# A change to a kernel

A Trainium2 kernel in raw Bass. Each change is traced through the code before it is run; then its result is given, and at the end why.

## The inputs

From the reference program:

~~~python
kernel_name = 'mk_prb_d1_jaxref_r8_678f8f'
_drawn_inputs = setup_inputs
def setup_inputs(seed: int=0):
    np.random.seed(seed)
    _w = jnp.asarray
    def _L0_attn_setup():
        import jax, jax.numpy as jnp
        import numpy as np
        B, T, H = (4, 512, 256)
        G_EPS = 0.5
        LN_EPS = 1e-05
        INIT_STD = 0.02
        def _g_log(x):
            return jnp.where(x >= 0, jnp.log(jax.nn.relu(x) + G_EPS), -jax.nn.softplus(-x))
        key = jax.random.key(seed)
        ks = jax.random.split(key, 4)
        return {'hidden_states': jax.random.normal(ks[0], (B, T, H), jnp.float32), 'W_z': jax.random.normal(ks[1], (H, H), jnp.float32) * INIT_STD, 'b_z': jnp.zeros((H,), jnp.float32), 'W_h': jax.random.normal(ks[2], (H, H), jnp.float32) * INIT_STD, 'b_h': jnp.zeros((H,), jnp.float32), 'ln_w': jnp.ones((H,), jnp.float32), 'ln_b': jnp.zeros((H,), jnp.float32), 'h0': jax.random.normal(ks[3], (H,), jnp.float32) * INIT_STD}
    _L0_attn_in = _L0_attn_setup()
    def _L0_ffn_setup():
        import jax, jax.numpy as jnp
        import numpy as np
        NUM_EXPERTS = 8
        TOP_K = 2
        HIDDEN = 256
        FFN = 704
        BATCH, SEQ = (2, 128)
        key = jax.random.key(seed)
        ks = jax.random.split(key, 5)
        scale = 0.02
        hidden_states = jax.random.normal(ks[0], (BATCH, SEQ, HIDDEN), dtype=jnp.float32)
        w_gate = jax.random.normal(ks[1], (NUM_EXPERTS, HIDDEN), dtype=jnp.float32) * scale
        w1 = jax.random.normal(ks[2], (NUM_EXPERTS, FFN, HIDDEN), dtype=jnp.float32) * scale
        w2 = jax.random.normal(ks[3], (NUM_EXPERTS, HIDDEN, FFN), dtype=jnp.float32) * scale
        w3 = jax.random.normal(ks[4], (NUM_EXPERTS, FFN, HIDDEN), dtype=jnp.float32) * scale
        return {'hidden_states': hidden_states, 'w_gate': w_gate, 'w1': w1, 'w2': w2, 'w3': w3}
    _L0_ffn_in = _L0_ffn_setup()
    _d = {'L0_attn_hidden_states': _L0_attn_in['hidden_states'], 'L0_attn_W_z': _L0_attn_in['W_z'], 'L0_attn_b_z': _L0_attn_in['b_z'], 'L0_attn_W_h': _L0_attn_in['W_h'], 'L0_attn_b_h': _L0_attn_in['b_h'], 'L0_attn_ln_w': _L0_attn_in['ln_w'], 'L0_attn_ln_b': _L0_attn_in['ln_b'], 'L0_attn_h0': _L0_attn_in['h0'], 'L0_ffn_w_gate': _L0_ffn_in['w_gate'], 'L0_ffn_w1': _L0_ffn_in['w1'], 'L0_ffn_w2': _L0_ffn_in['w2'], 'L0_ffn_w3': _L0_ffn_in['w3']}
    _x0 = _d['L0_attn_hidden_states']
    _d['L0_attn_hidden_states'] = jax.random.normal(jax.random.fold_in(jax.random.key(seed), 1), (2, 1024, 256), dtype=_x0.dtype)
    del _x0
    return _d
def setup_inputs(seed=0):
    import zlib
    import numpy as np
    out = dict(_drawn_inputs(seed))
    spreads = {'L0_attn_b_z': (0.0, 1.18),
     'L0_attn_b_h': (0.0, 0.939),
     'L0_attn_ln_w': (1.0, 0.2),
     'L0_attn_ln_b': (0.0, 0.389)}
    factors = {'L0_attn_h0': 64.0,
     'L0_ffn_w_gate': 6.286,
     'L0_ffn_w1': 5.52,
     'L0_ffn_w2': 5.451,
     'L0_ffn_w3': 5.452,
     'L0_attn_W_h': 6.592}
    for name, (base, spread) in spreads.items():
        noise = np.random.default_rng([zlib.crc32(name.encode()), seed]).standard_normal(out[name].shape)
        drawn = base * np.exp(spread * noise) if base else spread * noise
        out[name] = jnp.asarray(drawn.astype(out[name].dtype))
    for name, factor in factors.items():
        out[name] = (out[name] * factor).astype(out[name].dtype)
    return out
~~~

## The kernel

This version passes the check below. Parts that the changes do not touch are left out, as marked.

~~~python
import concourse.bass as bass
from concourse import mybir
from contextlib import ExitStack
P = 128
B, T, D = 2, 1024, 256
NTOK = B * T
NT = NTOK // P
Q = D // P
E, F = 8, 704
NTILES = (2 * NTOK + E * (P - 1)) // P
ORDER = (0, 2, 1, 3)
AT = (0, 0, 1, 2)
DEEP = 4
NCOL = -(-NTILES // DEEP) * DEEP + DEEP
LOOP = 4
SURE = 2 * NTOK // P + 1
FULL = F // P
HC = FULL + 1
TAIL = F - FULL * P
W13 = Q * 2 * F
WMAIN = W13 + FULL * D
WALL = WMAIN + D
LOADS = 5 * 16
PARTS_OF_H = 4
PIECES = 4
WP = WALL // PIECES
SMALL = [("wg", Q * E), ("bias", 2 * Q), ("h0", Q), ("wzh", Q * 2 * D), ("ln", 2 * D)]
FIRST = Q * E + 3 * Q
CH = 512
NCH = NTOK // CH
LN_EPS = 1e-5
NSTAT = B * (T + 1) * D
XD = D + 2
PARTS = [(0, 256), (256, 512), (512, F)]
SPLIT = 512
WARM = 96
FILL = 8
LAST_FILL = 12
BIG = 3.0e38
def build_program(nc, x, small, w_main, w_tail, out, xn_dram):
    fp32, f32r, i32 = mybir.dt.float32, mybir.dt.float32r, mybir.dt.int32
    u32, bf16 = mybir.dt.uint32, mybir.dt.bfloat16
    ALU, ACT, AX = mybir.AluOpType, mybir.ActivationFunctionType, mybir.AxisListType
    ds = bass.ds
    ctx = ExitStack()
    with ctx:
        def sb(name, shape, dt=fp32):
            return ctx.enter_context(nc.sbuf_tensor(name, shape, dt))
        def sem(name):
            return ctx.enter_context(nc.semaphore(name))
# ... lines 51 to 54 left out
        M = xnT_M[:, :].rearrange("p (g t) -> p g t", g=4)
        U = sb("U", [P, 2 * NTOK])
        Ug = U[:, :].rearrange("p (g t) -> p g t", g=4)
        A = sb("A", [P, 2 * NTOK])
# ... lines 59 to 64 left out
        def grid(v):
            return v.rearrange("p (q n) -> p q n", q=Q)
        def chunk_of(v, c):
            return grid(v[:, :])[:, :, c * CH:(c + 1) * CH]
        nns = [grid(tmp[:, 2 + c, :]) for c in range(NCH)]
        l2s = [grid(tmp[:, c, :]) for c in range(2)] + nns[2:]
        g_h = tflat[:, 0:F]
# ... lines 72 to 76 left out
        xT = sb("xT", [P, 2, 2, D], f32r)
        onehot_tile = hT[:, :, :].rearrange("p a n -> p (a n)")[:, 0:2 * NT * NCOL]
        onehot_pos = xT[:, :, :, :].rearrange("p a b n -> p a (b n)")
        work = sb("work", [P, DEEP * (XD + D)])
# ... lines 81 to 93 left out
        nmean = sb("nmean", [P, NT])
        ident = sb("ident", [P, P])
        tri = sb("tri", [P, P])
        ones = sb("ones", [P, P])
# ... lines 98 to 104 left out
        w12 = sb("w12", [P, 2, NT])
        first_pick = sb("first_pick", [P, NCOL])
        wrow = sb("wrow", [P, NCOL + 1])
        slot_i = sb("slot_i", [P, 3, 2 * NT], i32)
        scol = sb("scol", [P, 1], u32)
        gidx = sb("gidx", [P, NCOL], u32)
        sidx = sb("sidx", [P, NCOL], u32)
        eid = sb("eid", [P, NCOL], i32)
        tiles = sb("tiles", [P, 1], i32)
        plan_col = sb("plan_col", [P, 2])
        tiles_whole = sb("tiles_whole", [P, 1], i32)
        plan = sb("plan", [P, NCOL + 1], i32)
        u0 = sb("u0", [P, 4])
        u0t = sb("u0t", [P, 6, Q])
        gst = sb("gst", [P, 8, 6])
        gs = sb("gs", [P, 16])
        st3 = sb("st3", [P, 2, 6])
        mv3 = sb("mv3", [P, 2, 2])
        std = sb("std", [P, NT])
        at = [0]
        def ut(cols):
            at[0] += cols
            return work[:, at[0] - cols:at[0]]
        logit = ut(NT * E)
        t_a, t_b, hot1, hot2, slots = (ut(NT * E) for _ in range(5))
        tot = ut(E * NT)
        cum = ut(E * NT)
        keep = ut(E * NT)
        m12 = ut(2 * NT)
        idx8 = ut(2 * NT)
        slot_f, pos_f, tile_f, id_f = (ut(2 * NT) for _ in range(4))
        cnt, one8 = (ut(E) for _ in range(2))
        thr = ut(E * NT)
        dtab, dpad, dtok = (ut(NCOL) for _ in range(3))
        pad_row = ut(NCOL)
        hflat = hst[:, :]
        ht_at = [0]
        def pt(cols):
            ht_at[0] += cols
            return hflat[:, ht_at[0] - cols:ht_at[0]]
        cmp8 = pt(NCOL * E)
        ntile, tend, tstart, last = (pt(E) for _ in range(4))
        when = pt(3 * (E - 1))
        plan_f, eid_f = pt(NCOL + 1), pt(NCOL)
        PS = ctx.enter_context(nc.psum_tensor("PS", [P, 8 * 512], fp32))
        up_wide = PS[:, 0:2 * 512].rearrange("p (n m c) -> p n m c", n=2, m=2)
        w1_ps = [up_wide[:, :, 0, :], PS[:, 2 * 512:2 * 512 + F - SPLIT]]
        w3_ps = [up_wide[:, :, 1, :], PS[:, 2 * 512 + F - SPLIT:2 * 512 + 2 * (F - SPLIT)]]
        sls = [sl[:, 0:SPLIT].rearrange("p (n c) -> p n c", n=2), sl[:, SPLIT:F]]
        g_hs = [g_h[:, 0:SPLIT].rearrange("p (n c) -> p n c", n=2), g_h[:, SPLIT:F]]
        hT_ps = PS[:, 3 * 512:3 * 512 + HC * P]
        xT_ps = PS[:, 5 * 512:5 * 512 + D].rearrange("p (q n) -> p q n", q=Q)
        y_ps = PS[:, 6 * 512:6 * 512 + D]
        stat_ps = PS[:, 7 * 512:7 * 512 + 4]
        tr_ps = PS[:, 7 * 512:8 * 512]
        cumh_ps = PS[:, 7 * 512:8 * 512]
        xT0_ps, xT1_ps = (PS[:, b * 512:b * 512 + D].rearrange("p (q n) -> p q n", q=Q) for b in (7, 6))
        k_ps = PS[:, 0:2 * CH]
        yh_ps = PS[:, 2 * CH:4 * CH]
        cum_ps = PS[:, 4 * CH:6 * CH]
        rank_ps = PS[:, 6 * 512:6 * 512 + NT * E]
        tot_ps = PS[:, 6 * 512 + 128:6 * 512 + 128 + NT * E]
        table_ps = PS[:, 6 * 512 + 256:6 * 512 + 256 + NCOL]
        plan_ps = PS[0:1, 7 * 512 + D:7 * 512 + D + 2 * NCOL]
        logit_ps = PS[:, 7 * 512:7 * 512 + NT * E]
        warm_ps = PS[:, 7 * 512 + 256:7 * 512 + 256 + P]
        s_x = [sem(f"x_loaded{g}") for g in range(8)]
        s_small = sem("small_inputs_loaded")
        s_large = sem("projections_loaded")
        s_raw = sem("expert_loaded")
        s_const = sem("constants_made")
        s_pool = sem("pool_steps")
        s_dve = sem("dve_steps")
        s_act = sem("act_steps")
        s_xn = sem("xn_tiles_by_pool_ready")
        s_xo = sem("xn_tiles_by_act_ready")
        s_xnd = sem("xn_stored")
        s_xtr = sem("xn_transposed")
        s_xnT = sem("xnT_ready")
        s_lg = sem("logits_done")
        s_mr = sem("group_scales_ready")
        s_pick = sem("picks_ready")
        s_rank = sem("ranks_done")
        s_pos = sem("onehots_ready")
        s_posu = sem("onehots_used")
        s_idx = sem("tables_ready")
        s_gix = sem("gather_table_ready")
        s_rw = sem("routing_weights_ready")
        s_ws = sem("row_weights_ready")
        s_wl = sem("last_row_weights_ready")
        s_fill = sem("x_copied_to_result")
        s_ab = sem("attention_added")
        s_col = sem("plan_columns_ready")
        s_row = sem("plan_rows_ready")
        s_eid = sem("tile_experts_ready")
        s_ctl = sem("tile_plan_ready")
        s_zin = sem("gap_ready")
        s_zex = sem("gap_exp_done")
        s_u0a = sem("u0_exp_done")
        s_u0b = sem("u0_logs_done")
        s_u0i = sem("u0_inputs_ready")
        s_nb = sem("minus_b_h_ready")
        s_kp = sem("k_projected")
        s_k = sem("k_and_h_projected")
        s_kb = sem("kb_ready")
        s_yr = sem("k_and_h_read")
        s_e = sem("act_chain")
        s_l1 = sem("l1_ready")
        s_l3 = sem("l3_ready")
        s_ex = sem("l2_exp_done")
        s_l2 = sem("l2_ready")
        s_c = sem("c_ready")
        s_cum = sem("cumsum_done")
        s_cumh = sem("half_cumsum_done")
        s_E = sem("cumsum_read")
        s_Eh = sem("half_cumsum_read")
        s_uc = [sem(f"u_chunk_steps{c}") for c in range(4)]
# ... lines 222 to 225 left out
        s_sc = sem("scatter_column_ready")
        s_xt = sem("x_tile_transposed")
        s_xhi = sem("x_hi_ready")
        s_xlo = sem("x_lo_ready")
        s_up = sem("up_done")
# ... lines 231 to 262 left out
        def hold(eng, s, value):
            eng.wait_ge(s, value)
            eng.nop(nofuse=True)
        def tail(eng, tile, end=None, drain=None):
            used = eng.value_load(tiles[0:1, 0:1], min_val=SURE, max_val=NTILES)
            def nest(j):
                with eng.If(used > j):
                    tile((j - 1) // LOOP, (j - 1) % LOOP)
                    if j + 1 < NTILES:
                        nest(j + 1)
                    if drain:
                        drain(j)
                    eng.nop(nofuse=True)
            nest(SURE)
            if end:
                end(used)
        def wslot(e, part, a):
            return wflat[:, ds(e % 2 * (2 * WALL) + (a + part * WALL), WP)]
# ... lines 281 to 299 left out
                def row(w, a, b):
                    return w[ds(e, 1)][:, :, a:b].rearrange("a p n -> (a p) n")
# ... lines 302 to 307 left out
        def _(pool):
            n = [0]
            def step(ins):
                n[0] += 1
                ins.then_inc(s_pool, 1)
                pool.wait_ge(s_pool, n[0])
            pool.memset(ident[:, :], 0.0).then_inc(s_const, 1)
            pool.memset(ones[:, :], 1.0).then_inc(s_const, 1)
            pool.memset(tri[:, :], 1.0).then_inc(s_const, 1)
# ... lines 317 to 319 left out
            pool.wait_ge(s_const, 6)
            pool.affine_select(out=ident[:, :], in_=ident[:, :], compare_op=ALU.not_equal, fill=1.0, base=0,
                               pattern=[[-1, P]], channel_multiplier=1).then_inc(s_const, 1)
            pool.affine_select(out=tri[:, :], in_=tri[:, :], compare_op=ALU.is_gt, fill=0.0, base=0,
# ... lines 324 to 326 left out
            pool.iota(iota_c[:, :], [[1, P]], base=0, channel_multiplier=0,
                      allow_small_or_imprecise_dtypes=True).then_inc(s_const, 1)
            pool.iota(id_f.rearrange("p (k t) -> p k t", k=2), [[NTOK, 2], [P, NT]], base=1, channel_multiplier=1,
                      allow_small_or_imprecise_dtypes=True).then_inc(s_const, 1)
            pool.iota(pad_row, [[0, NCOL]], base=NTOK + 1, channel_multiplier=1,
                      allow_small_or_imprecise_dtypes=True).then_inc(s_const, 1)
            pool.memset(eps[:, :], LN_EPS).then_inc(s_const, 1)
            pool.wait_ge(s_const, 13)
# ... lines 335 to 341 left out
            def gather(j):
                if j >= DEEP:
                    pool.wait_ge(s_xt, j - DEEP + 1)
                    pool.wait_ge(s_ws, j - DEEP + 1)
                k = j % DEEP
                pool.indirect_dma_start(xg[:, k, :], None, xn_dram,
                                        bass.IndirectOffsetOnAxis(gidx[:, j:j + 1], 0)).then_inc(s_gt[k], 16)
            def rows_added(j, parts):
                if j:
                    pool.wait_ge(s_st, 16 * j)
                if j == 0:
                    pool.wait_ge(s_fill, 16)
                if parts:
                    pool.wait_ge(s_ab, 16 * parts)
            def scatter(j, parts):
                rows_added(j, parts)
                pool.wait_ge(s_y, j + 2)
                pool.indirect_dma_start(out, bass.IndirectOffsetOnAxis(sidx[:, j:j + 1], 0),
                                        ysb[:, j % DEEP, :], None, compute_op=ALU.add).then_inc(s_st, 16)
            def add_attention(j, before, parts):
                pool.wait_ge(s_p2, 4 * parts)
                rows_added(j, before)
                for m in range(before, parts):
                    pool.dma_start(out[4 * m * P:4 * (m + 1) * P, :].rearrange("(t p) d -> p t d", p=P),
                                   xn[:, 4 * m:4 * m + 4, :], accum_op=ALU.add).then_inc(s_ab, 16)
            def split_due(before, j):
                done = pool.value_load(plan[0:1, ds(j + 1, 1)], min_val=0, max_val=PIECES * (E - 1))
                with pool.If(before < done):
                    with pool.Fori(before, done) as p:
                        part = pool.snap(p % PIECES * WP)
                        hold(pool, s_hi, p + (PIECES + 1))
                        lo, hi = (wslot(p // PIECES + 1, n, part) for n in (1, 0))
                        pool.tensor_tensor(lo, raw[:, ds(part, WP)], hi.bitcast(fp32), ALU.subtract).then_inc(s_w, 1)
                return done
# ... lines 376 to 400 left out
            def drain(j):
                if j + DEEP < NTILES:
                    pool.wait_ge(s_gt[j % DEEP], 16 * ((j + DEEP) // DEEP + 1))
# ... lines 404 to 417 left out
        def _(act):
# ... lines 419 to 427 left out
            def chain(ins):
                e_steps[0] += 1
                ins.then_inc(s_e, 1)
                act.wait_ge(s_e, e_steps[0])
            def deviations(g):
                act.wait_ge(s_var0, g + 1)
                act.activation(std[:, 4 * g:4 * g + 4], mv[:, 4 * g:4 * g + 4, 1], ACT.Sqrt,
                               bias=eps[:, :]).then_inc(s_std0, 1)
            def normal(g):
                act.wait_ge(s_mr, g + 1)
                t = 4 * g + 1
                act.activation(xn[:, t, :], xn[:, t, :], ACT.Identity, scale=rstd[:, t:t + 1],
                               bias=nmean[:, t:t + 1]).then_inc(s_xo, 1)
            def evacuate(m):
                act.wait_ge(s_xtr, m + 1)
                act.activation(xnT[:, :, 2 * P * m:2 * P * (m + 1)].rearrange("p q (t n) -> p t q n", t=2),
                               PS[:, (4 + m % 2) * 512:(5 + m % 2) * 512].rearrange("p (t q n) -> p t q n", t=2, q=Q),
                               ACT.Copy).then_inc(s_xnT, 1)
            def k_part(c):
                act.wait_ge(s_kp, c + 1)
                for q in range(Q):
                    act.activation(chunk_of(U, c)[:, q, :], k_ps[:, q * CH:(q + 1) * CH], ACT.Identity,
                                   bias=bias_sb[:, 0, q:q + 1]).then_inc(s_kb, 1)
            def k_log(c):
                l1 = chunk_of(A, c)
                act.wait_ge(s_kb, 2 * c + 2)
                chain(act.activation(l1, chunk_of(U, c), ACT.Abs))
                chain(act.activation(l1, l1, ACT.Exp, scale=-1.0))
                act.activation(l1, l1, ACT.Ln, bias=1.0).then_inc(s_l1, 1)
            def h_part(c):
                act.wait_ge(s_k, c + 1)
                for sign, dst, b in ((1.0, chunk_of(xnT_M, c), bias_sb[:, 1, :]), (-1.0, nns[c], nbias[:, :])):
                    for q in range(Q):
                        act.activation(dst[:, q, :], yh_ps[:, q * CH:(q + 1) * CH], ACT.Relu,
                                       scale=sign, bias=b[:, q:q + 1]).then_inc(s_yr, 1)
            def h_log(c):
                act.wait_ge(s_yr, 4 * c + 4)
                act.activation(chunk_of(xnT_M, c), chunk_of(xnT_M, c), ACT.Ln, scale=2.0, bias=1.0).then_inc(s_l3, 1)
            def h_exp(c):
                act.wait_ge(s_yr, 4 * c + 4)
                if c >= 2:
                    act.wait_ge(s_uc[c], 1)
                act.activation(l2s[c], nns[c], ACT.Exp, scale=-1.0).then_inc(s_ex, 1)
            def h_log1p(c):
                act.wait_ge(s_ex, c + 1)
                act.activation(l2s[c], l2s[c], ACT.Ln, bias=1.0).then_inc(s_l2, 1)
# ... lines 474 to 500 left out
            def x_hi(j, slot, src=xT_ps):
                act.wait_ge(s_xt, j + 1)
                act.activation(xT[:, slot, 0, :].rearrange("p (q n) -> p q n", q=Q), src, ACT.Copy).then_inc(s_xhi, 1)
            def row_weight(j):
                k = j % DEEP
                act.wait_ge(s_gt[k], 16 * (j // DEEP + 1))
                act.activation(wrow[:, j:j + 1], xg[:, k, D:D + 1], ACT.Identity, scale=first_pick[:, j:j + 1],
                               bias=xg[:, k, D + 1:D + 2]).then_inc(s_ws, 1)
# ... lines 509 to 524 left out
            def h_hi(j):
                act.wait_ge(s_ht, j + 1)
                act.wait_ge(s_dn, j + 0)
                act.activation(hT[:, 0, :], hT_ps, ACT.Copy).then_inc(s_hhi, 1)
            def silu(j):
                for n in range(2):
                    act.wait_ge(s_up, 2 * j + (n + 1))
                    act.activation(sls[n], w1_ps[n], ACT.Silu).then_inc(s_silu, 1)
            def split_due(before, j):
                done = act.value_load(plan[0:1, ds(j + 1, 1)], min_val=0, max_val=PIECES * (E - 1))
                with act.If(before < done):
                    with act.Fori(before, done) as p:
                        part = act.snap(p % PIECES * WP)
                        hold(act, s_raw, p // PIECES * LOADS + 2 * LOADS)
                        act.activation(wslot(p // PIECES + 1, 0, part), raw[:, ds(part, WP)], ACT.Copy).then_inc(s_hi, 1)
                return done
# ... lines 541 to 547 left out
            def y_copy(j):
                act.wait_ge(s_dn, j + 1)
                act.wait_ge(s_ws, j + 1)
                if j >= DEEP:
                    act.wait_ge(s_st, 16 * (j - DEEP + 1))
                act.activation(ysb[:, j % DEEP, :], y_ps, ACT.Copy, scale=wrow[:, j:j + 1]).then_inc(s_y, 1)
            def decay(r):
                act.wait_ge(s_D, r + 1)
                act.activation(Dg[:, r, :], Dg[:, r, :], ACT.Exp).then_inc(s_De, 1)
            def increment(r):
                g = ORDER[r]
                act.wait_ge(s_Em, r + 1)
                act.activation(Ug[:, g, :], Ug[:, g, :], ACT.Exp).then_inc(s_Ee, 1)
            def scan_log(r):
                g = ORDER[r]
                act.wait_ge(s_S, r + 1)
                act.activation(Ug[:, g, :], Ug[:, g, :], ACT.Ln).then_inc(s_lS, 1)
            def deviation():
                act.wait_ge(s_var, 1)
                act.activation(gs[:, 15:16], stat_ps[:, 2:3], ACT.Sqrt, scale=1.0 / (NSTAT - 1)).then_inc(s_std, 1)
            def normal_exp(r):
                g = ORDER[r]
                act.wait_ge(s_norm, 1)
                act.activation(Ag[:, g, :], Ag[:, g, :], ACT.Exp, scale=gs[:, 8:9], bias=gs[:, 9:10]).then_inc(s_hx, 1)
            def row_deviations(h):
                act.wait_ge(s_p1, 3 * (4 * h + 4))
                act.activation(std[:, 8 * h:8 * h + 8], mv[:, 8 * h:8 * h + 8, 1], ACT.Sqrt,
                               bias=eps[:, :]).then_inc(s_std3, 1)
# ... lines 576 to 605 left out
            def roots(j):
                if j == 18:
                    deviation()
                else:
                    row_deviations((j - 23) // 4)
# ... lines 611 to 639 left out
            def last_copy(used):
                hold(act, s_ws, used)
                act.activation(wrow[:, NCOL:NCOL + 1], wrow[:, ds(used - 1, 1)], ACT.Copy).then_inc(s_wl, 1)
                act.wait_ge(s_wl, 1)
                hold(act, s_dn, used)
                act.activation(hst[:, 0:D], y_ps, ACT.Copy, scale=wrow[:, NCOL:NCOL + 1]).then_inc(s_y, 1)
            tail(act, tile, last_copy)
        @block.vector
        def _(dve):
            n = [0]
            def step(ins):
                n[0] += 1
                ins.then_inc(s_dve, 1)
                dve.wait_ge(s_dve, n[0])
# ... lines 654 to 657 left out
            def scales(g):
                group = slice(4 * g, 4 * g + 4)
                dve.wait_ge(s_std0, g + 1)
                step(dve.reciprocal(rstd[:, group], std[:, group]))
                dve.scalar_tensor_tensor(nmean[:, group], mv[:, group, 0], -1.0, rstd[:, group], ALU.mult,
                                         ALU.mult).then_inc(s_mr, 1)
# ... lines 664 to 690 left out
            def te(v):
                return v.rearrange("p (t e) -> p t e", e=E)
            def over_e(v):
                return v.rearrange("p (t a) -> p t a", a=1).to_broadcast([P, NT, E])
# ... lines 695 to 718 left out
            step(dve.tensor_tensor_scan(cum, keep, tot, 0.0, ALU.mult, ALU.add))
            step(dve.tensor_copy(cnt, cum.rearrange(et, e=E)[:, :, NT - 1]))
            step(dve.tensor_scalar(eid_f[:, 0:NT], iota_c[:, 0:NT], float(P), None, ALU.mult))
            step(dve.tensor_tensor(thr.rearrange(et, e=E), cnt.rearrange("p (e a) -> p e a", a=1).to_broadcast([P, E, NT]),
                                   eid_f[:, 0:NT].rearrange("p (a t) -> p a t", a=1).to_broadcast([P, E, NT]), ALU.is_gt))
            step(dve.tensor_reduce(ntile, thr.rearrange(et, e=E), AX.X, ALU.add))
            step(dve.tensor_scalar(ntile, ntile, 1.0, None, ALU.max))
            step(dve.tensor_tensor_scan(tend, one8, ntile, 0.0, ALU.mult, ALU.add))
            step(dve.tensor_tensor(tstart, tend, ntile, ALU.subtract))
            step(dve.tensor_tensor(cum, cum, tot, ALU.subtract))
            step(dve.scalar_tensor_tensor(cum.rearrange(et, e=E), tstart.rearrange("p (e a) -> p e a", a=1)
                                          .to_broadcast([P, E, NT]), float(P), cum.rearrange(et, e=E), ALU.mult, ALU.add))
            step(dve.tensor_tensor(te(slots), cum.rearrange("p (e t) -> p t e", e=E), te(rank_ps), ALU.add))
            for k, hot in ((0, hot1), (1, hot2)):
                step(dve.tensor_tensor(t_a, hot, slots, ALU.mult))
                step(dve.tensor_reduce(slot_f[:, k * NT:(k + 1) * NT], te(t_a), AX.X, ALU.add))
            step(dve.tensor_copy(slot_i[:, 0, :], slot_f))
            step(dve.tensor_scalar(slot_i[:, 1, :], slot_i[:, 0, :], P - 1, None, ALU.bitwise_and))
            step(dve.tensor_scalar(slot_i[:, 2, :], slot_i[:, 0, :], 7, None, ALU.logical_shift_right))
            step(dve.tensor_copy(pos_f, slot_i[:, 1, :]))
            step(dve.tensor_copy(tile_f, slot_i[:, 2, :]))
            oh = onehot_tile.rearrange("p (s c) -> p s c", c=NCOL)
            step(dve.tensor_tensor(oh, iota_c[:, 0:NCOL].rearrange("p (a c) -> p a c", a=1).to_broadcast([P, 2 * NT, NCOL]),
                                   tile_f.rearrange("p (s a) -> p s a", a=1).to_broadcast([P, 2 * NT, NCOL]), ALU.is_equal))
            step(dve.tensor_tensor(oh, oh.bitcast(fp32), id_f.rearrange("p (s a) -> p s a", a=1)
                                   .to_broadcast([P, 2 * NT, NCOL]), ALU.mult))
            n_at = len(AT) - 1
            def plan_columns():
                here = id_f[:, 0:1]
                step(dve.tensor_scalar(cmp8[:, 0:E], tend, here, None, ALU.is_lt))
                dve.tensor_scalar(last, tend, -1.0, None, ALU.add)
                dve.tensor_scalar(tiles[:, :], tend[:, E - 1:E], float(SURE), None, ALU.max)
                when3 = when.rearrange("p (a e) -> p a e", a=n_at)
                for k, at in enumerate(AT[1:]):
                    dve.tensor_scalar(when3[:, k, 1:], tstart[:, 1:E - 1], float(at), None, ALU.add)
                    dve.tensor_scalar(when3[:, k, 0:1], tstart[:, 0:1], float(at), None, ALU.add)
                step(dve.tensor_reduce(eid_f[:, 0:1], cmp8[:, 0:E], AX.X, ALU.add))
                dve.tensor_scalar(plan_col[:, 0:1], eid_f[:, 0:1], float(E - 1), None, ALU.min)
                dve.tensor_scalar(tiles_whole[:, :], tiles[:, :], -1, None, ALU.add)
                step(dve.tensor_tensor(when3, when3, last[:, 0:E - 1].rearrange("p (a e) -> p a e", a=1)
                                       .to_broadcast([P, n_at, E - 1]), ALU.min))
                step(dve.tensor_scalar(when, when, here, None, ALU.is_lt))
                dve.tensor_reduce(plan_f[:, 0:1], when, AX.X, ALU.add)
                step(dve.tensor_reduce(plan_f[:, 1:2], when[:, 0:E - 1], AX.X, ALU.add))
                dve.tensor_tensor(plan_col[:, 1:2], plan_f[:, 0:1], plan_f[:, 1:2], ALU.add).then_inc(s_col, 1)
                dve.memset(plan[0:1, 0:1], 0)
            def plan_rows():
                dve.wait_ge(s_row, 1)
                dve.tensor_copy(eid[0:1, :], plan_ps[:, 0:NCOL])
                dve.tensor_copy(plan[0:1, 1:NCOL + 1], plan_ps[:, NCOL:2 * NCOL]).then_inc(s_ctl, 1)
                dve.wait_ge(s_ctl, 1)
                dve.sem_inc(s_eid, 1)
            for m in range(2 * NT // 4):
                if m >= 2:
                    dve.wait_ge(s_posu, m - 1)
                dve.tensor_tensor(onehot_pos[:, m % 2, :].rearrange("p (s c) -> p s c", c=P),
                                  iota_c[:, :].rearrange("p (a c) -> p a c", a=1).to_broadcast([P, 4, P]),
                                  pos_f[:, 4 * m:4 * m + 4].rearrange("p (s a) -> p s a", a=1).to_broadcast([P, 4, P]),
                                  ALU.is_equal).then_inc(s_pos, 1)
            dve.wait_ge(s_posu, 2 * NT // 4)
            step(dve.tensor_copy(dtab, table_ps))
            step(dve.scalar_tensor_tensor(dpad, dtab, 0.0, pad_row, ALU.is_equal, ALU.mult))
            step(dve.tensor_scalar(dtab, dtab, -1.0, None, ALU.add))
            step(dve.tensor_scalar(dtok, dtab, float(NTOK), float(-NTOK), ALU.is_ge, ALU.mult))
            step(dve.tensor_tensor(dtok, dtok, dtab, ALU.add))
            dve.tensor_scalar(gidx[:, :], dtok, 0.0, None, ALU.max).then_inc(s_gix, 1)
            step(dve.tensor_scalar(first_pick[:, :], dtab, float(NTOK), None, ALU.is_lt))
            step(dve.tensor_tensor(dpad, dpad, dtok, ALU.add))
            dve.tensor_copy(sidx[:, :], dpad).then_inc(s_idx, 1)
            dve.wait_ge(s_idx, 1)
            u_steps, a_steps = [0] * NCH, [0] * NCH
            def u_step(c, ins):
                u_steps[c] += 1
                ins.then_inc(s_uc[c], 1)
            def a_step(c, ins):
                a_steps[c] += 1
                ins.then_inc(s_ac[c], 1)
            def u_wait(c):
                dve.wait_ge(s_c, c + 1)
                if u_steps[c]:
                    dve.wait_ge(s_uc[c], u_steps[c])
            def softplus(c):
                dve.wait_ge(s_l1, c + 1)
                dve.scalar_tensor_tensor(chunk_of(A, c), chunk_of(U, c), 0.0, chunk_of(A, c), ALU.max,
                                         ALU.add).then_inc(s_c, 1)
            def add_l3(c):
                dve.wait_ge(s_l3, c + 1)
                u_wait(c)
                u_step(c, dve.tensor_tensor(chunk_of(U, c), chunk_of(U, c), chunk_of(xnT_M, c), ALU.add))
            def less_n(c):
                dve.wait_ge(s_yr, 4 * c + 4)
                u_wait(c)
                u_step(c, dve.tensor_tensor(chunk_of(U, c), chunk_of(U, c), nns[c], ALU.subtract))
            def less_l2(c):
                dve.wait_ge(s_l2, c + 1)
                u_wait(c)
                u_step(c, dve.tensor_tensor(chunk_of(U, c), chunk_of(U, c), l2s[c], ALU.subtract))
            def add_cumsum(c):
                dve.wait_ge(s_cum, c + 1)
                u_wait(c)
                u_step(c, dve.tensor_tensor(chunk_of(U, c), chunk_of(U, c), grid(cum_ps), ALU.add))
                ins = dve.tensor_tensor(chunk_of(A, c), chunk_of(A, c), grid(cum_ps), ALU.add)
                a_step(c, ins)
                dve.wait_ge(s_ac[c], 1)
                dve.sem_inc(s_E, 1)
            def add_half(c, q):
                n = 2 * (c - 2) + (1 - q)
                dve.wait_ge(s_cumh, n + 1)
                u_wait(c)
                u_step(c, dve.tensor_tensor(chunk_of(U, c)[:, q, :], chunk_of(U, c)[:, q, :], cumh_ps, ALU.add))
                a_step(c, dve.tensor_tensor(chunk_of(A, c)[:, q, :], chunk_of(A, c)[:, q, :], cumh_ps, ALU.add))
            def x_lo(j, slot, src=xT_ps):
                dve.wait_ge(s_xhi, j + 1)
                hi, lo = (xT[:, slot, n, :].rearrange("p (q n) -> p q n", q=Q) for n in range(2))
                dve.tensor_tensor(lo, src, hi.bitcast(fp32), ALU.subtract).then_inc(s_xlo, 1)
            def h_lo(j):
                dve.wait_ge(s_hhi, j + 1)
                dve.tensor_tensor(hT[:, 1, :], hT_ps, hT[:, 0, :].bitcast(fp32), ALU.subtract).then_inc(s_hlo, 1)
            def gate(j):
                for n in range(2):
                    dve.wait_ge(s_silu, 2 * j + (n + 1))
                    dve.tensor_tensor(g_hs[n], sls[n], w3_ps[n], ALU.mult).then_inc(s_g, 1)
            def run_max(r):
                g = ORDER[r]
                for c in (2 * (g % 2), 2 * (g % 2) + 1):
                    dve.wait_ge(s_uc[c], u_steps[c])
                dve.tensor_tensor_scan(M[:, g, :], Ug[:, g, :], Ug[:, g, :], u0[:, g:g + 1],
                                       ALU.max, ALU.max).then_inc(s_M, 1)
            def max_steps(r):
                g = ORDER[r]
                dve.wait_ge(s_M, r + 1)
                dve.tensor_tensor(Dg[:, r, 0:1], u0[:, g:g + 1], M[:, g, 0:1], ALU.subtract)
                dve.tensor_tensor(Dg[:, r, 1:T], M[:, g, 0:T - 1], M[:, g, 1:T], ALU.subtract).then_inc(s_D, 1)
            def less_max(r):
                g = ORDER[r]
                dve.tensor_tensor(Ug[:, g, :], Ug[:, g, :], M[:, g, :], ALU.subtract).then_inc(s_Em, 1)
            def run_scan(r):
                g = ORDER[r]
                dve.wait_ge(s_De, r + 1)
                dve.wait_ge(s_Ee, r + 1)
                dve.tensor_tensor_scan(Ug[:, g, :], Dg[:, r, :], Ug[:, g, :], 1.0, ALU.mult,
                                       ALU.add).then_inc(s_S, 1)
            def plus_max(r):
                g = ORDER[r]
                dve.wait_ge(s_lS, r + 1)
                dve.tensor_tensor(Ug[:, g, :], Ug[:, g, :], M[:, g, :], ALU.add).then_inc(s_L, 1)
            def logh(r):
                g = ORDER[r]
                dve.wait_ge(s_L, r + 1)
                for c in (2 * (g % 2), 2 * (g % 2) + 1):
                    dve.wait_ge(s_ac[c], a_steps[c])
                dve.tensor_tensor(Ag[:, g, :], Ug[:, g, :], Ag[:, g, :], ALU.subtract).then_inc(s_lh, 1)
            def log_stats(r):
                g = ORDER[r]
                dve.wait_ge(s_lh, r + 1)
                for m in (2 * g, 2 * g + 1):
                    ins = dve.bn_stats(gst[:, m, :], A[:, 512 * m:512 * (m + 1)])
                return ins
            def sums():
                step(log_stats(3))
                step(dve.bn_aggr(gs[:, 0:2], gst[:, :, :].rearrange("p a b -> p (a b)")))
                step(dve.tensor_reduce(gs[:, 2:3], u0[:, :], AX.X, ALU.add))
                dve.scalar_tensor_tensor(gs[:, 3:4], gs[:, 0:1], float(2 * NTOK), gs[:, 2:3], ALU.mult,
                                         ALU.add).then_inc(s_mean_in, 1)
            def squares():
                dve.wait_ge(s_mean, 1)
                step(dve.tensor_scalar(gs[:, 4:5], stat_ps[:, 0:1], 1.0 / NSTAT, None, ALU.mult))
                step(dve.tensor_scalar(gs[:, 5:6], gs[:, 0:1], gs[:, 4:5], None, ALU.subtract))
                step(dve.scalar_tensor_tensor(gs[:, 6:7], gs[:, 5:6], gs[:, 5:6], gs[:, 1:2], ALU.mult, ALU.add))
                step(dve.tensor_scalar(gs[:, 10:14], u0[:, :], gs[:, 4:5], None, ALU.subtract))
                step(dve.tensor_tensor(gs[:, 10:14], gs[:, 10:14], gs[:, 10:14], ALU.mult))
                step(dve.tensor_reduce(gs[:, 14:15], gs[:, 10:14], AX.X, ALU.add))
                dve.scalar_tensor_tensor(gs[:, 7:8], gs[:, 6:7], float(2 * NTOK), gs[:, 14:15], ALU.mult,
                                         ALU.add).then_inc(s_var_in, 1)
            def normaliser():
                dve.wait_ge(s_std, 1)
                step(dve.reciprocal(gs[:, 8:9], gs[:, 15:16]))
                step(dve.scalar_tensor_tensor(gs[:, 9:10], gs[:, 4:5], -1.0, gs[:, 8:9], ALU.mult, ALU.mult))
                dve.sem_inc(s_norm, 1)
            def row_stats(m):
                rows = xn[:, 2 * m:2 * m + 2, :]
                dve.wait_ge(s_htr, m + 1)
                dve.tensor_tensor(rows, tr_ps.rearrange("p (t d) -> p t d", t=2), rows, ALU.add).then_inc(s_p1, 1)
                dve.wait_ge(s_p1, 3 * m + 1)
                for t in range(2):
                    ins = dve.bn_stats(st3[:, t, :], xn[:, 2 * m + t, :])
                ins.then_inc(s_p1, 1)
                dve.wait_ge(s_p1, 3 * m + 2)
                for t in range(2):
                    ins = dve.bn_aggr(mv[:, 2 * m + t, :], st3[:, t, :])
                ins.then_inc(s_p1, 1)
            def row_scales(h):
                dve.wait_ge(s_std3, h + 1)
                dve.reciprocal(rstd[:, 8 * h:8 * h + 8], std[:, 8 * h:8 * h + 8]).then_inc(s_rs3, 1)
                dve.wait_ge(s_rs3, h + 1)
            def last_norm(m):
                for t in range(2 * m, 2 * m + 2):
                    ins = dve.scalar_tensor_tensor(xn[:, t, :], xn[:, t, :], mv[:, t, 0:1], lnwb[:, 0, :],
                                                   ALU.subtract, ALU.mult)
                ins.then_inc(s_p2, 1)
                dve.wait_ge(s_p2, 2 * m + 1)
                for t in range(2 * m, 2 * m + 2):
                    ins = dve.scalar_tensor_tensor(xn[:, t, :], xn[:, t, :], rstd[:, t:t + 1], lnwb[:, 1, :],
                                                   ALU.mult, ALU.add)
                ins.then_inc(s_p2, 1)
            softplus(0)
            softplus(1)
            plan_columns()
            add_cumsum(0)
            x_lo(0, 0, xT0_ps)
            less_l2(0)
            less_l2(1)
            add_cumsum(1)
            x_lo(1, 1, xT1_ps)
            softplus(2)
            dve.wait_ge(s_u0b, 2)
            step(dve.tensor_tensor(u0t[:, 5, :], u0t[:, 3, :], u0t[:, 4, :], ALU.subtract))
            for b in range(B):
                step(dve.tensor_tensor(u0[:, :].rearrange("p (q b) -> p q b", b=B)[:, :, b], u0t[:, 5, :],
                                       u0t[:, 0, :], ALU.add))
            gate(0)
            plan_rows()
            h_lo(0)
            add_l3(0)
            softplus(3)
            def between(j):
                if j == 1:
                    less_n(0)
                if j == 2:
                    less_n(2)
                if j in (4, 5, 6, 7):
                    add_half(j // 2, 1 - j % 2)
                if j == 3:
                    run_max(0)
                if j in (8, 9):
                    run_max(j - 6)
                if j in (10, 12):
                    run_scan(j - 10)
                if 13 <= j <= 16:
                    plus_max(j - 13)
                if 20 <= j <= 27:
                    row_stats(j - 20)
            def after(j):
                if j == 1:
                    add_l3(1)
                    less_n(1)
                if j == 2:
                    less_n(3)
                if j == 3:
                    max_steps(0)
                    less_max(0)
                if j == 4:
                    run_max(1)
                if j == 5:
                    max_steps(1)
                    less_max(1)
                if j == 6:
                    add_l3(2)
                    add_l3(3)
                if j == 7:
                    less_l2(2)
                    less_l2(3)
                if j in (8, 9):
                    max_steps(j - 6)
                    less_max(j - 6)
                if j in (11, 12):
                    run_scan(1 if j == 11 else 3)
                if 13 <= j <= 16:
                    logh(j - 13)
                    if j < 16:
# ... lines 989 to 1009 left out
            for i in range(8):
                for u in range(LOOP):
                    tile(i, u, True)
            tail(dve, tile)
        @block.tensor
        def _(pe):
            pe.wait_ge(s_const, 5)
            def warm(times):
                for _ in range(times):
                    pe.matmul(warm_ps, ones_b[:, :], ones_b[:, :], start=True, stop=True)
            warm(WARM)
            pe.wait_ge(s_const, 13)
            pe.wait_ge(s_small, 16)
            def project(c, mat, parts=(0, 1, 2, 3)):
                base = 2 * CH * mat
                if c and mat == 0:
                    pe.wait_ge(s_kb, 2 * c)
                if c and mat == 1:
                    pe.wait_ge(s_yr, 4 * c)
                for n in parts:
                    qo, q = n // Q, n % Q
                    ins = pe.matmul(PS[:, base + qo * CH:base + (qo + 1) * CH],
                                    wzh_sb[:, q, mat, qo * P:(qo + 1) * P], xnT[:, q, c * CH:(c + 1) * CH],
                                    start=(q == 0), stop=(q == Q - 1))
                if n == 3:
                    ins.then_inc(s_k if mat else s_kp, 1)
            def cumsum(c):
                pe.wait_ge(s_c, c + 1)
                if c:
                    pe.wait_ge(s_E, c)
                pe.matmul(cum_ps[:, 0:CH], tri[:, :], chunk_of(A, c)[:, 0, :], start=True, stop=True)
                pe.matmul(cum_ps[:, CH:2 * CH], ones[:, :], chunk_of(A, c)[:, 0, :], start=True, stop=False)
                pe.matmul(cum_ps[:, CH:2 * CH], tri[:, :], chunk_of(A, c)[:, 1, :], start=False,
                          stop=True).then_inc(s_cum, 1)
            def half_cumsum(c, q):
                n = 2 * (c - 2) + (1 - q)
                pe.wait_ge(s_c, c + 1)
                if n:
                    pe.wait_ge(s_ac[(n - 1) // 2 + 2], (n - 1) % 2 + 1)
                if q:
                    pe.matmul(cumh_ps, ones[:, :], chunk_of(A, c)[:, 0, :], start=True, stop=False)
                pe.matmul(cumh_ps, tri[:, :], chunk_of(A, c)[:, q, :], start=(q == 0), stop=True).then_inc(s_cumh, 1)
            def logits(k):
                pe.wait_ge(s_xnT, k + 1)
                for t in (2 * k, 2 * k + 1):
                    for q in range(Q):
                        ins = pe.matmul(logit_ps[:, t * E:(t + 1) * E], xnT[:, q, t * P:(t + 1) * P],
                                        wg_sb[:, q, :], start=(q == 0), stop=(q == Q - 1))
                return ins
            for m in range(NT // 2):
                pe.wait_ge(s_xn, 3 * (m // 2) + (3 if m % 2 else 1))
                pe.wait_ge(s_xo, m // 2 + 1)
                if m >= 2:
                    pe.wait_ge(s_xnT, m - 1)
                for t in range(2):
                    for q in range(Q):
                        col = (4 + m % 2) * 512 + (t * Q + q) * P
                        ins = pe.transpose(PS[:, col:col + P], xn[:, 2 * m + t, q * P:(q + 1) * P], ident[:, :])
                ins.then_inc(s_xtr, 1)
                if m < 2:
                    warm(FILL)
                else:
                    if m == 2:
                        pe.wait_ge(s_large, 16)
                        pe.wait_ge(s_xnT, 2)
                    project(0, (m - 2) // 4, ((m - 2) % 4,))
                if m:
                    logits(m - 1)
            logits(NT // 2 - 1).then_inc(s_lg, 1)
            project(0, 1, (2, 3))
            project(1, 0)
            pe.wait_ge(s_pick, 1)
            pe.matmul(rank_ps, tri_b[:, :], pick_b[:, :], start=True, stop=True)
            pe.matmul(tot_ps, ones_b[:, :], pick_b[:, :], start=True, stop=True).then_inc(s_rank, 1)
            project(1, 1)
            project(2, 0)
            project(2, 1)
            for m in range(2 * NT // 4):
                pe.wait_ge(s_pos, m + 1)
                for s in range(4):
                    r = 4 * m + s
                    ins = pe.matmul(table_ps, onehot_pos[:, m % 2, s * P:(s + 1) * P],
                                    onehot_tile[:, r * NCOL:(r + 1) * NCOL], start=(r == 0), stop=(r == 2 * NT - 1))
                ins.then_inc(s_posu, 1)
                if 3 <= m < 7:
                    project(3, 0, (m - 3,))
            def x_tile(j, k, val, dst=xT_ps):
                pe.wait_ge(s_gt[k], val)
                for q in range(Q):
                    ins = pe.transpose(dst[:, q, :], xg[:, k, q * P:(q + 1) * P], ident[:, :])
                ins.then_inc(s_xt, 1)
            project(3, 1)
            cumsum(0)
            x_tile(0, 0, 16, xT0_ps)
            x_tile(1, 1, 16, xT1_ps)
            cumsum(1)
            def either(e, products):
                if isinstance(e, int):
                    products(e % 2)
                    return
                with pe.If(e % 2 > 0):
                    products(1)
                with pe.Else():
                    products(0)
            def up(j, slot, e, late=None):
                pe.wait_ge(s_xlo, j + 1)
                hold(pe, s_w, PIECES * e + (PIECES - 1))
                def products(w):
                    for parts in ((0, 1), (2,)):
                        if late and 2 in parts:
                            late()
                        for q in range(Q):
                            for xpart, wpart in ((0, 0), (0, 1), (1, 0)):
                                for n in parts:
                                    at, cols = 512 * n, 2 * (PARTS[n][1] - PARTS[n][0])
                                    ins = pe.matmul(PS[:, at:at + cols], xT[:, slot, xpart, q * P:(q + 1) * P],
                                                    wbuf[:, w, wpart, q * 2 * F + at:q * 2 * F + at + cols],
                                                    start=(q == 0 and xpart == 0 and wpart == 0),
                                                    stop=(q == Q - 1 and xpart == 1))
                        ins.then_inc(s_up, 1)
                either(e, products)
            def down(j, e):
                pe.wait_ge(s_w, PIECES * e + PIECES)
                pe.wait_ge(s_y, j + 1)
                hold(pe, s_hhi, j + 1)
                def products(w):
                    for hpart, wparts in ((0, (0, 1)), (1, (0,))):
                        if hpart:
                            hold(pe, s_hlo, j + 1)
                        for c in range(HC):
                            for wpart in wparts:
                                ins = pe.matmul(y_ps, hT[:, hpart, c * P:(c + 1) * P],
                                                wbuf[:, w, wpart, W13 + c * D:W13 + (c + 1) * D],
                                                start=(c == 0 and hpart == 0 and wpart == 0),
                                                stop=(c == HC - 1 and hpart == 1))
                    ins.then_inc(s_dn, 1)
                either(e, products)
            def h_tile(j):
                for c in range(HC):
                    if c * P in (0, SPLIT):
                        pe.wait_ge(s_g, 2 * j + (2 if c else 1))
                    a = min(c * P, F - P)
                    ins = pe.transpose(hT_ps[:, c * P:(c + 1) * P], g_h[:, a:a + P], ident[:, :])
                ins.then_inc(s_ht, 1)
            pe.wait_ge(s_kb, 2 * NCH)
            up(0, 0, 0, lambda: pe.wait_ge(s_yr, 4 * NCH))
            pe.wait_ge(s_col, 1)
            for n in range(2):
                ins = pe.matmul(plan_ps[:, n * NCOL:(n + 1) * NCOL], plan_col[:, n:n + 1], ident[:, 0:NCOL], start=True, stop=True)
            ins.then_inc(s_row, 1)
            pe.wait_ge(s_E, 2)
            h_tile(0)
            pe.wait_ge(s_eid, 1)
            def expert(j):
                return pe.value_load(eid[0:1, ds(j, 1)], min_val=0, max_val=E - 1)
            r_before, r_e = pe.alloc_register("expert_before"), pe.alloc_register("expert")
            pe.reg_mov(r_before, 0)
            pe.reg_mov(r_e, expert(1))
            def sum_all(src, col, s_in, s_out):
                pe.wait_ge(s_in, 1)
                pe.matmul(stat_ps[:, col:col + 1], ones[:, :], src, start=True, stop=True).then_inc(s_out, 1)
            def h_back(m):
                pe.wait_ge(s_hx, 2 if m < 4 else 4)
                if m:
                    pe.wait_ge(s_p1, 3 * m - 2)
                for t in range(2):
                    for q in range(Q):
                        col, at = (t * Q + q) * P, q * NTOK + (2 * m + t) * P
                        ins = pe.transpose(tr_ps[:, col:col + P], A[:, at:at + P], ident[:, :])
                ins.then_inc(s_htr, 1)
            def between(j):
                if j in (4, 5, 6, 7):
                    half_cumsum(j // 2, 1 - j % 2)
                if 20 <= j <= 27:
                    h_back(j - 20)
            def behind(j):
                if j == 17:
                    sum_all(gs[:, 3:4], 0, s_mean_in, s_mean)
                if j == 18:
                    sum_all(gs[:, 7:8], 2, s_var_in, s_var)
            def tile(i, u, hooks=False):
                j = LOOP * i + (1 + u)
                before, e = (pe.snap(r, min_val=0, max_val=E - 1) for r in (r_before, r_e))
                up(j, (1 + u) % 2, e)
                if not isinstance(j, int) or j < NTILES - 1:
                    x_tile(j + 1, (2 + u) % DEEP, 16 * i + 16 * ((2 + u) // DEEP + 1))
                if hooks:
                    between(j)
                down(j - 1, before)
                if hooks:
                    behind(j)
                pe.reg_mov(r_before, e)
                pe.reg_mov(r_e, expert(j + 1))
                h_tile(j)
            for i in range(8):
                for u in range(LOOP):
                    tile(i, u, True)
            def last_down(used):
                warm(LAST_FILL)
                down(used - 1, pe.snap(r_before, min_val=0, max_val=E - 1))
            tail(pe, tile, last_down)
def kernel(**inputs):
    import numpy as _np
    import concourse.bacc as _bacc
    from concourse import mybir as _mybir
    from concourse.bass_utils import run_bass_kernel_spmd as _run
    a = {k: _np.ascontiguousarray(v) for k, v in inputs.items()}
    w1, w2, w3 = a["L0_ffn_w1"], a["L0_ffn_w2"], a["L0_ffn_w3"]
    up = _np.concatenate([w[:, a:b] for a, b in PARTS for w in (w1, w3)], 1).transpose(0, 2, 1).reshape(E, Q, P, 2 * F).transpose(0, 2, 1, 3)
    dn = w2.transpose(0, 2, 1)
    main = _np.concatenate([up.reshape(E, P, W13),
                            dn[:, 0:FULL * P].reshape(E, FULL, P, D).transpose(0, 2, 1, 3).reshape(E, P, FULL * D)], 2)
    zh = _np.stack([a["L0_attn_W_z"].T, a["L0_attn_W_h"].T], 1)
# ... lines 1223 to 1238 left out
    args = [nc.dram_tensor(n, v.shape, f32, kind="ExternalInput").ap() for n, v in arrays.items()]
    args.append(nc.dram_tensor("out", [NTOK + P, D], f32, kind="ExternalOutput").ap())
    args.append(nc.dram_tensor("xn_dram", [NTOK, XD], f32).ap())
# ... lines 1242 to 1245 left out
~~~

## The check

Each version is built for the chip and then run in the instruction-level simulator with its race detector on. The run must end, and the outputs must be finite and agree with the reference within bounds. A version can fail by a data race, a semaphore race, a deadlock, NaN or inf, wrong values, a read of memory that it has not written, or a refusal by the build. The simulator fills memory that was never written with NaN and refuses most reads of bytes that still belong to an earlier tile.

## Change 1, to the kernel above

~~~diff
--- before.py
+++ after.py
@@ -165,7 +165,7 @@
         rank_ps = PS[:, 6 * 512:6 * 512 + NT * E]
         tot_ps = PS[:, 6 * 512 + 128:6 * 512 + 128 + NT * E]
         table_ps = PS[:, 6 * 512 + 256:6 * 512 + 256 + NCOL]
-        plan_ps = PS[0:1, 7 * 512 + D:7 * 512 + D + 2 * NCOL]
+        plan_ps = PS[0:1, 6 * 512 + D:6 * 512 + D + 2 * NCOL]
         logit_ps = PS[:, 7 * 512:7 * 512 + NT * E]
         warm_ps = PS[:, 7 * 512 + 256:7 * 512 + 256 + P]
         s_x = [sem(f"x_loaded{g}") for g in range(8)]
@@ -764,6 +764,7 @@
                 dve.memset(plan[0:1, 0:1], 0)
             def plan_rows():
                 dve.wait_ge(s_row, 1)
+                dve.wait_ge(s_xhi, 2)
                 dve.tensor_copy(eid[0:1, :], plan_ps[:, 0:NCOL])
                 dve.tensor_copy(plan[0:1, 1:NCOL + 1], plan_ps[:, NCOL:2 * NCOL]).then_inc(s_ctl, 1)
                 dve.wait_ge(s_ctl, 1)
@@ -926,6 +927,7 @@
             plan_columns()
             add_cumsum(0)
             x_lo(0, 0, xT0_ps)
+            plan_rows()
             less_l2(0)
             less_l2(1)
             add_cumsum(1)
@@ -937,7 +939,6 @@
                 step(dve.tensor_tensor(u0[:, :].rearrange("p (q b) -> p q b", b=B)[:, :, b], u0t[:, 5, :],
                                        u0t[:, 0, :], ALU.add))
             gate(0)
-            plan_rows()
             h_lo(0)
             add_l3(0)
             softplus(3)
@@ -1101,6 +1102,10 @@
             project(3, 1)
             cumsum(0)
             x_tile(0, 0, 16, xT0_ps)
+            pe.wait_ge(s_col, 1)
+            for n in range(2):
+                ins = pe.matmul(plan_ps[:, n * NCOL:(n + 1) * NCOL], plan_col[:, n:n + 1], ident[:, 0:NCOL], start=True, stop=True)
+            ins.then_inc(s_row, 1)
             x_tile(1, 1, 16, xT1_ps)
             cumsum(1)
             def either(e, products):
@@ -1151,20 +1156,16 @@
                     a = min(c * P, F - P)
                     ins = pe.transpose(hT_ps[:, c * P:(c + 1) * P], g_h[:, a:a + P], ident[:, :])
                 ins.then_inc(s_ht, 1)
-            pe.wait_ge(s_kb, 2 * NCH)
-            up(0, 0, 0, lambda: pe.wait_ge(s_yr, 4 * NCH))
-            pe.wait_ge(s_col, 1)
-            for n in range(2):
-                ins = pe.matmul(plan_ps[:, n * NCOL:(n + 1) * NCOL], plan_col[:, n:n + 1], ident[:, 0:NCOL], start=True, stop=True)
-            ins.then_inc(s_row, 1)
-            pe.wait_ge(s_E, 2)
-            h_tile(0)
-            pe.wait_ge(s_eid, 1)
             def expert(j):
                 return pe.value_load(eid[0:1, ds(j, 1)], min_val=0, max_val=E - 1)
             r_before, r_e = pe.alloc_register("expert_before"), pe.alloc_register("expert")
             pe.reg_mov(r_before, 0)
+            pe.wait_ge(s_eid, 1)
             pe.reg_mov(r_e, expert(1))
+            pe.wait_ge(s_kb, 2 * NCH)
+            up(0, 0, 0, lambda: pe.wait_ge(s_yr, 4 * NCH))
+            pe.wait_ge(s_E, 2)
+            h_tile(0)
             def sum_all(src, col, s_in, s_out):
                 pe.wait_ge(s_in, 1)
                 pe.matmul(stat_ps[:, col:col + 1], ones[:, :], src, start=True, stop=True).then_inc(s_out, 1)
~~~

### Trace

1. The hunks, in order.
- Hunk 1 moves `plan_ps` from bank 7 to bank 6, partition 0. `NTILES` = (4096 + 1016)//128 = 39, `NCOL` = 40 + 4 = 44, so it covers columns 256..343 of bank 6.
- Hunk 2 adds `dve.wait_ge(s_xhi, 2)` in `plan_rows`.
- Hunks 3 and 4 move `plan_rows()` on DVE from after `gate(0)` to just after `x_lo(0, 0, xT0_ps)`; semaphores `s_row`, `s_ctl`, `s_eid`.
- Hunk 5 moves the wait on `s_col` and the two plan matmuls on PE to between `x_tile(0, ...)` and `x_tile(1, ...)`.
- Hunk 6 moves the wait on `s_eid` and the load of `expert(1)` ahead of `up(0, ...)` and `h_tile(0)`.

2. Who shares the new bytes? `table_ps` is bank 6, columns 256..299 on all partitions, overlapping `plan_ps`. Its last PE write is in the one-hot loop; its read is `step(dve.tensor_copy(dtab, table_ps))`, which DVE waits out before `plan_columns()`. The plan matmuls wait on `s_col`, incremented on completion of a later DVE instruction. The overwrite is ordered after the read. `rank_ps` and `tot_ps` (columns 0..255) are read earlier still, also under `step`.

3. Operands. `plan_col` is written in `plan_columns` before `s_col`, as before; `ident[:, 0:44]` is unchanged. Each matmul writes 44 fp32 columns in one bank, with `start=True, stop=True`. The Trainium skill, "PSUM — Partial Sum Buffer", states that a first matmul clears the bank's written-bits but not its data, so columns 256..299 survive the second matmul. No accumulation group is open in bank 6 then: the table group ended at r = 31.

4. Can the new PE wait on `s_col` stall? DVE order is `softplus(0)`, `softplus(1)`, `plan_columns()`; these need `s_l1` 1 and 2, which depend on projections PE issued earlier. `s_col` arrives without anything from later PE code.

5. Bank 6 conflict between the DVE read of `plan_ps` and `xT1_ps` (bank 6, columns 0..255)? PE's `x_tile(1)` writes it and raises `s_xt` to 2; `x_hi(1)` on ACT waits `s_xt` ≥ 2, reads it and raises `s_xhi` to 2. `plan_rows` waits `s_xhi` ≥ 2, so its reads follow both. The next PE write of bank 6 is `y_ps` in `down(0)`, behind `pe.wait_ge(s_eid, 1)`, which follows the reads through `s_ctl`. In the other direction, `x_hi(0)` reads bank 7, now free of the plan matmuls. Closed on the printed lines.

6. Does the new wait on `s_xhi` ≥ 2 form a cycle? DVE now blocks there before `less_l2(0)`, `less_l2(1)`, `add_cumsum(1)`, `softplus(2)`. `x_hi(1)` needs `x_tile(1)`, which needs `s_gt[1]` and `s_col` only. It also needs everything ahead of it on ACT. The ACT sequence is left out (lines 474 to 500 and 509 to 547 in part). The printed ACT wait on DVE progress is `act.wait_ge(s_uc[c], 1)` in `h_exp(c)` for c ≥ 2; the first step on `s_uc[2]` is `less_n(2)` at j == 2, which in the passing order lies after `x_lo(1)`, itself waiting `s_xhi` ≥ 2. So `h_exp(2)` cannot precede `x_hi(1)`. Only DVE work between the new place and `x_lo(1)` matters: `s_uc[0]`, `s_uc[1]`, `s_ac[1]`, `s_E` 2. No printed ACT function waits on those.

7. Reuse of `tmp`: `l2s[0]`, `l2s[1]` are slots 0 and 1, `nns` slots 2..5, so `h_part` and `h_exp` need no `less_l2` wait.

8. PE waiting on `s_eid` before `up(0)`: DVE raises it after `add_cumsum(0)` (`s_cum` 1, from `cumsum(0)`), `x_lo(0)`, `s_row` and `s_xhi` 2. All PE producers precede the wait. `cumsum(1)` waits `s_E` 1 from `add_cumsum(0)`, earlier on DVE. `x_hi(1)` must not sit behind `silu(0)` on ACT; the passing code has `x_lo(1)` before `gate(0)`, which suggests but does not show it, and the line is left out.

9. Orders lost by the move. `eid` and `plan` are now written earlier: `eid_f` and `plan_f` are separate views, `eid` and `plan` own tensors, and `s_ctl`, `s_eid` are still raised once. Formerly `plan_rows` came after `s_row`, which followed `up(0)`; `h_lo(0)` still waits `s_hhi` 1. Bank 7's later writer `half_cumsum(2, 1)` comes at j = 4, after `up(0)` waited `s_xlo` 1. `up(0)` keeps its waits `s_kb` 8 and `s_yr` 16; `h_tile(0)` keeps `s_E` 2, guarding `cum_ps` in bank 4 against `hT_ps`.

10. Weighing. No printed line gives a race or cycle. The riskiest new access is the DVE read of `plan_ps` in bank 6 beside `xT1_ps`, closed by `dve.wait_ge(s_xhi, 2)`. The remaining doubt is a cycle through the unseen ACT order. A pass is expected.

Verdict before the run: it passes the check (chance of passing: 77 in 100).

### Result

The version passed the check.

## Why change 1 passed

A near version failed with a data race:

~~~text
PsumBankConflict: PSUM bank conflict (core 0): DVE READ(PS) and the earlier Activation READ(PS) both use PSUM bank 6, partitions 0-31, and nothing orders them: the earlier instruction is Activation instruction #67 and engine DVE is only synchronized with Activation instructions through #66.
Prior Instruction I-3018 : ACT Activation wait:S[x_tile_transposed]>=2 out=[dt.float32r@xT_set+512:[[1024, 128], [1, 256]]] in=[dt.float32@PS_set+3072:[[4096, 128], [1, 256]], 0, 1, 0] func=ActivationFunctionType.Copy  update:S[x_hi_ready]++1
Current Instruction I-6009 : DVE TensorCopy wait:S[x_tile_transposed]>=2 out=[dt.int32@eid_set:[[44, 1], [1, 44]]] in=[dt.float32@PS_set+3328:[[4096, 1], [1, 44]]] 
~~~

From that version to this one:

~~~diff
--- before.py
+++ after.py
@@ -765,5 +765,5 @@
             def plan_rows():
                 dve.wait_ge(s_row, 1)
-                dve.wait_ge(s_xt, 2)
+                dve.wait_ge(s_xhi, 2)
                 dve.tensor_copy(eid[0:1, :], plan_ps[:, 0:NCOL])
                 dve.tensor_copy(plan[0:1, 1:NCOL + 1], plan_ps[:, NCOL:2 * NCOL]).then_inc(s_ctl, 1)
~~~

The change puts `plan_ps` at columns 256..343 of bank 6, partition 0, beside `xT1_ps` at columns 0..255, and moves its DVE read earlier. The deciding rule is in the Trainium skill, "PSUM — Partial Sum Buffer": two engines on one bank and 32-partition quadrant at once collide, even read against read and at disjoint columns. The message applies the same rule.

The near version waited with `dve.wait_ge(s_xt, 2)`. That orders DVE after PE's transposes in `x_tile(1, 1, 16, xT1_ps)`, but the same count releases ACT's `x_hi(1)`. I-3018 is that copy: it reads `PS_set+3072` (6 × 512, the start of bank 6) and raises `x_hi_ready`. I-6009 is the copy into `eid`, reading `PS_set+3328` (3072 + 256). Both wait on `x_tile_transposed` ≥ 2, so nothing orders them.

`dve.wait_ge(s_xhi, 2)` waits for the completion of that ACT copy, which itself waits for `s_xt` ≥ 2, so one line covers both the PE write and the ACT read. Before the change the read lay in bank 7, behind `x_lo(0, 0, xT0_ps)` and its wait on `s_xhi` ≥ 1. The later PE write `y_ps` stays behind `pe.wait_ge(s_eid, 1)`. A run on the chip: not run.

The trace in hindsight. Step 5 decided it: `s_xhi` ≥ 2 puts the `plan_ps` reads after PE's write and ACT's read of bank 6. It rested on a left-out call of `x_hi(1)` with `xT1_ps`; I-3018 confirms it.

Step 6 is false as a sole case: "The printed ACT wait on DVE progress is" `s_uc[c]`. On the printed lines ACT also waits on `s_var0`, `s_mr`, `s_D`, `s_Em`, `s_S`, `s_norm` and `s_p1`, which DVE raises. None is raised between the new place and `x_lo(1)`, so the conclusion stands. Its "`s_gt[1]` and `s_col` only" is also too narrow: PE issues in order, so `x_tile(1)` also follows the waits in `project(3, 1)` (`s_yr` 12), `cumsum(0)` (`s_c` 1) and `x_tile(0)` (`s_gt[0]`), none of which needs DVE work after the new place.

Steps 6 and 8 rested on the left-out ACT order. The finished run settles that doubt: there is no cycle, so `x_hi(1)` does not sit behind `silu(0)`.

To carry over. When a PSUM view or its read moves into a bank that another engine also reads, check that the wait covers that other reader's completion. A wait on the producer's semaphore releases both readers at once.
